# A change to a kernel

A Trainium2 kernel in raw Bass. Each change is traced through the code before it is run; then its result is given, and at the end why.

## The inputs

From the reference program:

~~~python
kernel_name = 'mk_recurrent_d1_jaxref_r4_dbd21a'
_drawn_inputs = setup_inputs
def setup_inputs(seed: int=0):
    np.random.seed(seed)
    _w = jnp.asarray
    def _L0_attn_setup():
        import jax, jax.numpy as jnp
        import numpy as np
        K_FACTOR = 0.5
        key = jax.random.key(seed)
        k1, k2, k3, k4 = jax.random.split(key, 4)
        B, S, H, I = (1, 512, 1024, 2752)
        x = jax.random.normal(k1, (B, S, H), dtype=jnp.float32)
        w_gate = jax.random.normal(k2, (I, H), dtype=jnp.float32) * 0.02
        w_up = jax.random.normal(k3, (I, H), dtype=jnp.float32) * 0.02
        w_down = jax.random.normal(k4, (H, I), dtype=jnp.float32) * 0.02
        return {'x': x, 'w_gate': w_gate, 'w_up': w_up, 'w_down': w_down}
    _L0_attn_in = _L0_attn_setup()
    def _L0_ffn_setup():
        import jax, jax.numpy as jnp
        import numpy as np
        D = 1024
        F = 2752
        B, S = (4, 512)
        key = jax.random.key(seed)
        k_x, k_g, k_u, k_d = jax.random.split(key, 4)
        scale = 0.02
        return {'x': jax.random.normal(k_x, (B, S, D), dtype=jnp.float32), 'W_gate': jax.random.normal(k_g, (F, D), dtype=jnp.float32) * scale, 'W_up': jax.random.normal(k_u, (F, D), dtype=jnp.float32) * scale, 'W_down': jax.random.normal(k_d, (D, F), dtype=jnp.float32) * scale}
    _L0_ffn_in = _L0_ffn_setup()
    _d = {'L0_attn_x': _L0_attn_in['x'], 'L0_attn_w_gate': _L0_attn_in['w_gate'], 'L0_attn_w_up': _L0_attn_in['w_up'], 'L0_attn_w_down': _L0_attn_in['w_down'], 'L0_ffn_W_gate': _L0_ffn_in['W_gate'], 'L0_ffn_W_up': _L0_ffn_in['W_up'], 'L0_ffn_W_down': _L0_ffn_in['W_down']}
    _x0 = _d['L0_attn_x']
    _d['L0_attn_x'] = jax.random.normal(jax.random.fold_in(jax.random.key(seed), 1), (4, 512, 1024), dtype=_x0.dtype)
    del _x0
    return _d
def setup_inputs(seed=0):
    import zlib
    import numpy as np
    out = dict(_drawn_inputs(seed))
    spreads = {}
    factors = {}
    for name, (base, spread) in spreads.items():
        noise = np.random.default_rng([zlib.crc32(name.encode()), seed]).standard_normal(out[name].shape)
        drawn = base * np.exp(spread * noise) if base else spread * noise
        out[name] = jnp.asarray(drawn.astype(out[name].dtype))
    for name, factor in factors.items():
        out[name] = (out[name] * factor).astype(out[name].dtype)
    return out
~~~

## The kernel

This version passes the check below. Parts that the changes do not touch are left out, as marked.

~~~python
from contextlib import ExitStack
import concourse.bass as bass
from concourse import mybir
F32 = mybir.dt.float32
F32R = mybir.dt.float32r
U32 = mybir.dt.uint32
I16 = mybir.dt.int16
BF16 = mybir.dt.bfloat16
ALU = mybir.AluOpType
ACT = mybir.ActivationFunctionType
P = 128
TOKENS = 2048
H = 1024
I = 2752
K_ZERO = int(0.5 * I)
EPS = 1e-5
TB = 512
NB = TOKENS // TB
NT = TB // P
KC = H // P
SLAB = 512
NS = I // SLAB
REST = I - NS * SLAB
SLABS = NS + 1
NJ = -(-I // P)
TAIL = I - (NJ - 1) * P
RING = 4
AHEAD = RING - 1
A_TILES = NS * KC + KC // 2
B_TILES = 2 * NJ
TILES = A_TILES + B_TILES + 2 * NJ
TURNS = TILES // RING
REST0 = NS * KC
B0 = A_TILES
BD0 = B0 + B_TILES
AD0 = BD0 + NJ
ROUNDS = 31
DVE_ROWS = 2
ACT_ROWS = NT - DVE_ROWS
PAIRS = 4
GROUPS = NJ // PAIRS
ROUNDS_FIRST = 2
ROUNDS_GROUP = 5
ROUNDS_B = ROUNDS_FIRST + ROUNDS_GROUP * GROUPS
ROUNDS_AT = (0, 1, 3, 4)
CHECK_AT = 5
MASKS_AT = (7, 10, 13, 16)
EARLY = 9
LOOP4 = NJ // 4 - 1
OUT_POOL = 3
assert TILES % RING == 0 and B0 % RING == 0 and BD0 % RING == 0 and AD0 % RING == 2
assert 2 * TAIL == P and NJ == PAIRS * GROUPS + 2 and NJ == 4 * LOOP4 + 6
assert ROUNDS_B + len(ROUNDS_AT) == ROUNDS and len(MASKS_AT) == NT
assert 4 * REST * 4 <= 4 * H and I % 2 == 0 and TOKENS % TB == 0
def width(m):
    if REST0 <= m < B0:
        return 4 * REST
    return H // 2 if BD0 - 2 <= m < BD0 else H
def build(nc, x, w_a, w_rest, w_b, w_tail, wd_b, wd_a, out):
    x_v = x.rearrange("(b t p) h -> b p t h", t=NT, p=P)
    out_v = out.rearrange("(b t p) h -> b p t h", t=NT, p=P)
    split = nc.dram_tensor("split", (TILES, P, 2, H), F32, kind="Internal").ap()
    base = -(-nc.sbuf_base // 64) * 64
    with ExitStack() as ctx:
        place = [base]
        def at(name, words_shape, dt, offset):
            return nc.alloc_sbuf_tensor_at(name, [P, *words_shape], dt, offset=offset)
        def take(nbytes):
            got = place[0]
            place[0] += -(-nbytes // 32) * 32
            assert place[0] <= nc.sbuf_usable_end, place[0]
            return got
        def sem(name):
            return ctx.enter_context(nc.semaphore(name))
        xn_at = take(2 * KC * TB * 4)
        xnT = at("xnT", [2, KC, TB], F32R, xn_at)
        hid_ring = at("hid_ring", [RING, 2, TB], F32R, xn_at)
        key_buf = at("key_buf", [NJ * TB], F32, take(NJ * TB * 4))
        keys = key_buf[:, 0:NT * I].rearrange("p (t i) -> p t i", t=NT)
        key_bits = keys.bitcast(U32)
        hid_a = key_buf[:, :].rearrange("p (j n) -> p j n", j=NJ)
        prods = at("prods", [NT, I], F32, take(NT * I * 4))
        hid_buf = at("hid_buf", [NJ * TB], F32, take(NJ * TB * 4))
        hid_b = hid_buf[:, :].rearrange("p (j n) -> p j n", j=NJ)
        silu_g = hid_buf[:, 0:NT * H].rearrange("p (t h) -> p t h", t=NT)
        x_res = hid_buf[:, NT * H:2 * NT * H].rearrange("p (t h) -> p t h", t=NT)
        ring_at = take(RING * 2 * H * 4)
        w_split = [at(f"w_split{q}", [2, H], F32R, ring_at + q * 8 * H) for q in range(RING)]
        w_hi = [w_split[q][:, 0, :] for q in range(RING)]
        w_lo = [w_split[q][:, 1, :] for q in range(RING)]
        w_raw = [at(f"w_raw{q}", [H], F32, ring_at + q * 8 * H + 4 * H) for q in range(RING)]
        ranks = at("ranks", [I], I16, take(2 * I))
        signs = at("signs", [I], BF16, take(2 * I))
        ident = at("ident", [P], F32, take(4 * P))
        def small(name, shape, dt=F32):
            n = 4
            for s in shape:
                n *= s
            return at(name, shape, dt, take(n))
        stats = small("stats", [NT, 2, 6])
        mean_var = small("mean_var", [NT, 2])
# ... lines 102 to 105 left out
        bit = small("bit", [NT], U32)
        cand = small("cand", [NT], U32)
        accept = small("accept", [NT], U32)
        ones = small("ones", [NT], U32)
        counts = small("counts", [NT])
        limits = small("limits", [NT])
        sign_sum = small("sign_sum", [NT])
        need2 = small("need2", [1])
        found_f = found[:, :].bitcast(F32)
        cand_f = cand[:, :].bitcast(F32)
        ps = ctx.enter_context(nc.psum_tensor("ps", [P, 8, TB], F32))
        landed = [sem(f"landed{q}") for q in range(RING)]
        spilled = [sem(f"spilled{q}") for q in range(RING)]
        tiles_done = sem("tiles_done")
        hi_ready = sem("hi_ready")
        lo_ready = sem("lo_ready")
        x_landed = [sem(f"x_landed{t}") for t in range(NT)]
        xres_landed = sem("xres_landed")
        ln_step = sem("ln_step")
        xn_normed = sem("xn_normed")
        xn_turned = sem("xn_turned")
        xn_hi = sem("xn_hi")
        xn_ready = sem("xn_ready")
        a_mm = sem("a_mm")
        a_silu = sem("a_silu")
# ... lines 131 to 159 left out
        def columns(buf, j):
            return buf[:, j, :] if isinstance(j, int) else buf[:, bass.ds(j, 1), :].rearrange("p o n -> p (o n)")
        @block.sync
        def _(sp):
            sp.sem_inc(tiles_done, RING)
            sp.sem_inc(stored, 16)
            def raw_source(m):
                if m < REST0:
                    return w_a[m]
                if m < B0:
                    return w_rest[m - REST0]
                if m < BD0 - 2:
                    return w_b[m - B0]
                if m < BD0:
                    return w_tail[m - (BD0 - 2)]
                return wd_b[m - BD0] if m < AD0 else wd_a[m - AD0]
            def load_raw(m):
                q = m % RING
                sp.wait_ge(tiles_done, m + 1)
                if m >= RING:
                    sp.wait_ge(spilled[q], 16 * (m // RING))
                sp.dma_start(w_raw[q][:, 0:width(m)], raw_source(m)).then_inc(landed[q], 16)
            def spill(m):
                q, w = m % RING, width(m)
                sp.wait_ge(lo_ready, m + 1)
                sp.dma_start(split[m, :, :, 0:w], w_split[q][:, :, 0:w].bitcast(F32)).then_inc(spilled[q], 16)
            def load_split(b, m, i=None):
                q, w = m % RING, width(m)
                if i is None:
                    n, src = b * TILES + m, split[m]
                else:
                    n, src = b * TILES + i * RING + m, split[bass.ds(i * RING + m, 1)].rearrange("o p s n -> (o p) s n")
                sp.wait_ge(tiles_done, n + 1)
                sp.dma_start(w_split[q][:, :, 0:w].bitcast(F32), src[:, :, 0:w]).then_inc(landed[q], 16)
            def residual(b):
                sp.wait_ge(tiles_done, b * TILES + (AD0 + 2 + RING))
                sp.dma_start(x_res, x_v[bass.ds(b, 1)].rearrange("o p t h -> (o p) t h")).then_inc(xres_landed, 16)
            def next_x(b):
                for t in range(NT):
                    sp.dma_start(prods[:, t, 0:H], x_v[bass.ds(b, 1), :, t, :].rearrange("o p h -> (o p) h")).then_inc(x_landed[t], 16)
            def store(b):
                for t in range(NT):
                    if t < OUT_POOL:
                        sp.wait_ge(out_ready, b * OUT_POOL + (t + 1))
                    else:
                        sp.wait_ge(out_last, b * (NT - OUT_POOL) + (t - OUT_POOL + 1))
                    sp.dma_start(out_v[bass.ds(b, 1), :, t, :].rearrange("o p h -> (o p) h"), x_res[:, t, :]).then_inc(stored, 16)
            for t in range(NT):
                sp.dma_start(prods[:, t, 0:H], x_v[0][:, t, :]).then_inc(x_landed[t], 16)
            load_raw(0)
            load_raw(1)
            for m in range(2, TILES):
                load_raw(m)
                spill(m - 2)
                if m == AD0 + 5:
                    residual(0)
                    next_x(1)
            spill(TILES - 2)
            spill(TILES - 1)
            for q in range(RING):
                sp.wait_ge(spilled[q], 16 * TURNS)
            for q in range(AHEAD):
                load_split(1, q)
            store(0)
            def later(b, last):
                load_split(b, AHEAD)
                with sp.Fori(1, REST0 // RING) as i:
                    for q in range(RING):
                        load_split(b, q, i)
                for m in range(REST0, B0):
                    load_split(b, m)
                with sp.Fori(0, (BD0 - RING - B0) // RING) as i:
                    for q in range(RING):
                        load_split(b, B0 + q, i)
                for m in range(BD0 - RING, BD0):
                    load_split(b, m)
                with sp.Fori(0, (AD0 + 6 - BD0) // RING) as i:
                    for q in range(RING):
                        load_split(b, BD0 + q, i)
                residual(b)
                if not last:
                    next_x(b + 1)
                with sp.Fori(0, (TILES - AD0 - 6) // RING) as i:
                    for q in range(RING):
                        load_split(b, AD0 + 6 + q, i)
                if not last:
                    for q in range(AHEAD):
                        load_split(b + 1, q)
                store(b)
            with sp.Fori(1, NB - 1) as b:
                later(b, False)
            later(NB - 1, True)
            sp.wait_ge(stored, 16 * NT * NB + 16)
        @block.tensor
        def _(pe):
            def run(b, first_block):
                def weights(m, i=0):
                    if first_block:
                        pe.wait_ge(lo_ready, i * RING + (m + 1))
                    else:
                        pe.wait_ge(landed[m % RING], (b * TURNS + i + m // RING) * 16 + 16)
                def down_tile(t, q, s, first=False, last=False):
                    hi = hid_ring[:, s, 0, t * P:(t + 1) * P]
                    lo = hid_ring[:, s, 1, t * P:(t + 1) * P]
                    passes = ((hi, w_hi[q]), (hi, w_lo[q])) if last else ((hi, w_hi[q]), (hi, w_lo[q]), (lo, w_hi[q]))
                    for n, (h, w) in enumerate(passes):
                        for half in range(2):
                            ins = pe.matmul(ps[:, 2 * t + half, :], h, w[:, half * TB:(half + 1) * TB],
                                            start=(first and n == 0), stop=(last and n == 1))
                    return ins
                def down(m, hid_n, q, s, i=0, first=False, order=range(NT), bank_free=None):
                    weights(m, i)
                    pe.wait_ge(hid_lo, hid_n + 1)
                    for t in order:
                        for semaphore, value in bank_free(t) if bank_free else ():
                            pe.wait_ge(semaphore, value)
                        ins = down_tile(t, q, s, first)
                    ins.then_inc(tiles_done, 1)
                def down_last(m, hid_n, at, mm):
                    weights(m)
                    weights(m + 1)
                    pe.wait_ge(hid_lo, hid_n + 2)
                    for t in range(NT):
                        for j in (NJ - 2, NJ - 1):
                            ins = down_tile(t, (at + j) % RING, j % RING, last=(j == NJ - 1))
                            if t == NT - 1:
                                ins.then_inc(tiles_done, 1)
                        if t < NT - 1:
                            ins.then_inc(mm, 1)
                def down_rest(at, hid_at, mm):
                    for j in range(1, RING):
                        down(at + j, b * (2 * NJ) + hid_at + j, (at + j) % RING, j)
                    with pe.Fori(1, LOOP4) as i:
                        for r in range(RING):
                            down(at + r, b * (2 * NJ) + i * RING + (hid_at + r), (at + r) % RING, r, i)
                    for j in range(LOOP4 * RING, NJ - 2):
                        down(at + j, b * (2 * NJ) + hid_at + j, (at + j) % RING, j % RING)
                    down_last(at + (NJ - 2), b * (2 * NJ) + hid_at + (NJ - 2), at, mm)
                for k in range(KC):
                    if k % (KC // 2) == 0:
                        pe.wait_ge(xn_normed, b * (2 * NT) + (k // (KC // 2) + 1) * NT)
                    pe.wait_ge(ad_free, b * NT + (k // 2 + 1))
                    for t in range(NT):
                        ins = pe.transpose(ps[:, k, t * P:(t + 1) * P], prods[:, t, k * P:(k + 1) * P], ident[:, :])
                    ins.then_inc(xn_turned, 1)
                def a_products(k, q, gate, up, first_of_slab):
                    wide = gate.stop - gate.start
                    first, last = k == 0, k == KC - 1
                    for t in range(NT):
                        if first:
                            pe.wait_ge(a_free, first_of_slab + (t + 1))
                            pe.wait_ge(xn_ready, b * KC + (2 * t + 2))
                        hi = xnT[:, 0, k, t * P:(t + 1) * P]
                        lo = xnT[:, 1, k, t * P:(t + 1) * P]
# ... lines 314 to 322 left out
                with pe.Fori(0, NS) as s:
                    for k in range(KC):
                        weights(k, s * (KC // RING))
                        a_products(k, k % RING, slice(0, SLAB), slice(SLAB, 2 * SLAB),
                                   b * (SLABS * NT) + s * NT).then_inc(tiles_done, 1)
                for k in range(KC):
                    if k % 2 == 0:
# ... lines 330 to 333 left out
                    if k % 2 == 1:
                        ins.then_inc(tiles_done, 1)
                def b_tile(q, bank, chunks, first, last):
                    for n, k in enumerate(chunks):
                        hi = w_hi[q][:, n * P:(n + 1) * P]
                        lo = w_lo[q][:, n * P:(n + 1) * P]
                        pe.matmul(ps[:, bank, :], hi, xnT[:, 0, k, :], start=(first and n == 0), stop=False)
                        pe.matmul(ps[:, bank, :], hi, xnT[:, 1, k, :], start=False, stop=False)
                        ins = pe.matmul(ps[:, bank, :], lo, xnT[:, 0, k, :], start=False, stop=(last and k == KC - 1))
                    ins.then_inc(tiles_done, 1)
                def b_chunk(i, c, tail=False):
                    pe.wait_ge(b_free, b * NJ + i * PAIRS + (c + 1))
                    pe.wait_ge(a_free, b * (SLABS * NT) + (SLABS * NT + c + 1))
                    for u in range(2):
                        m = B0 + 2 * c + u
                        weights(m, i * 2)
                        if tail:
                            b_tile(m % RING, 2 * c, range(u * KC // 2, (u + 1) * KC // 2), u == 0, u == 1)
                        else:
                            b_tile(m % RING, 2 * c + u, range(KC), True, True)
                with pe.Fori(0, GROUPS) as i:
                    for c in range(PAIRS):
                        b_chunk(i, c)
                b_chunk(GROUPS, 0)
                b_chunk(GROUPS, 1, tail=True)
                def after_b(t):
                    last_in_pair = NJ - 2 + t if t < 2 else NJ - 6 + t
                    return [(b_free, b * NJ + (PAIRS + last_in_pair + 1))]
                down(BD0, b * (2 * NJ), BD0 % RING, 0, 0, True, (2, 3, 0, 1), after_b)
                down_rest(BD0, 0, bd_mm)
                pe.wait_ge(masked, b * NT + NT)
                for j in range(NJ):
                    if j < 8:
                        pe.wait_ge(g_ready, b * NT + (j // 2 + 1))
                    elif j < NJ - 1:
                        pe.wait_ge((ha_even, ha_odd)[j % 2], b * (NJ // 2) + (j - 8) // 2 + 1)
                    if j == NJ - 2:
                        pe.wait_ge(ha_odd, b * (NJ // 2) + (j - 7) // 2 + 1)
                    rows = P if j < NJ - 1 else TAIL
                    for t in range(NT):
                        ins = pe.transpose(ps[0:rows, j % 8, t * P:(t + 1) * P], prods[:, t, j * P:j * P + rows], ident[:, :])
                    ins.then_inc(turned, 1)
                def after_turn(t):
                    turns = (NJ - 1 - 2 * t) // 8 * 4 + t + 1
                    return [(ha_even, b * (NJ // 2) + turns), (ha_odd, b * (NJ // 2) + turns)]
                down(AD0, b * (2 * NJ) + NJ, AD0 % RING, 0, 0, True, (3, 0, 1, 2), after_turn)
                down_rest(AD0, NJ, ad_mm)
            pe.wait_ge(ident_ready, 2)
            run(0, True)
            with pe.Fori(1, NB) as b:
                run(b, False)
        @block.scalar
        def _(act):
            def run(b, first_block):
                def hi(m):
                    if first_block and m < TILES:
                        q, w = m % RING, width(m)
                        act.wait_ge(landed[q], m // RING * 16 + 16)
                        act.activation(w_hi[q][:, 0:w], w_raw[q][:, 0:w], ACT.Copy).then_inc(hi_ready, 1)
                def hid_split(dst, src, rows=P):
                    act.activation(hid_ring[0:rows, dst, 0, :], src[0:rows], ACT.Copy).then_inc(hid_hi, 1)
                def count(n):
                    act.wait_ge(cand_ready, b * (ROUNDS + 1) + n + 1)
                    for t in range(DVE_ROWS, NT):
                        if t > DVE_ROWS:
                            act.wait_ge(act_counted, b * (ROUNDS * ACT_ROWS) + n * ACT_ROWS + (t - DVE_ROWS))
                        act.activation(signs[:, :], keys[:, t, :], ACT.Sign, bias=cand_f[:, t:t + 1], scale=-1.0,
                                       accum_out=counts[:, t:t + 1]).then_inc(act_counted, 1)
                for k in range(KC):
                    act.wait_ge(xn_turned, b * KC + (k + 1))
                    act.activation(xnT[:, 0, k, :], ps[:, k, :], ACT.Copy).then_inc(xn_hi, 1)
                for q in range(AHEAD):
                    hi(q)
                def silu_a(s, t, wide, last_tile):
                    if t < NT - 1:
                        act.wait_ge(a_mm, b * (SLABS * (NT - 1)) + s * (NT - 1) + (t + 1))
                    else:
                        act.wait_ge(tiles_done, last_tile + 1 + RING)
                    act.activation(keys[:, t, bass.ds(s * SLAB, wide)], ps[:, 2 * t, 0:wide], ACT.Silu).then_inc(a_silu, 1)
                if first_block:
                    for m in range(AHEAD, B0 + AHEAD):
                        if m == B0 + AHEAD - 1:
                            for t in range(NT):
                                silu_a(NS, t, REST, B0 - 1)
                        elif m <= REST0 + AHEAD and m >= KC + AHEAD - 1 and (m - AHEAD + 1) % KC == 0:
                            for t in range(NT):
                                silu_a((m - AHEAD + 1) // KC - 1, t, SLAB, m - AHEAD)
                        hi(m)
                else:
                    with act.Fori(0, NS) as s:
                        for t in range(NT):
                            silu_a(s, t, SLAB, b * TILES + s * KC + (KC - 1))
                    for t in range(NT):
                        silu_a(NS, t, REST, b * TILES + (B0 - 1))
                act.wait_ge(stored, b * (16 * NT) + 16)
                def silu_b(i, c, rows=P, tiles=1):
                    act.wait_ge(tiles_done, b * TILES + i * (2 * PAIRS) + (B0 + 2 * c + tiles + RING))
                    act.activation(columns(hid_b, i * PAIRS + c)[0:rows], ps[0:rows, 2 * c, :], ACT.Silu).then_inc(b_silu, 1)
                def group(i):
                    for c in range(PAIRS):
                        if first_block:
                            hi(B0 + 2 * (i * PAIRS + c) + 3)
                        silu_b(i, c)
                        count(i * ROUNDS_GROUP + (ROUNDS_FIRST + c + c // 3))
                        if c == 2:
                            count(i * ROUNDS_GROUP + (ROUNDS_FIRST + c + 1))
                        if first_block:
                            hi(B0 + 2 * (i * PAIRS + c) + 4)
                for n in range(ROUNDS_FIRST):
                    count(n)
                if first_block:
                    for i in range(GROUPS):
                        group(i)
                else:
                    with act.Fori(0, GROUPS) as i:
                        group(i)
                hi(BD0 - 4 + 3)
                silu_b(GROUPS, 0)
                hi(BD0)
                for j in range(AHEAD):
                    if j == 0:
                        act.wait_ge(tiles_done, b * TILES + (BD0 - 1 + RING))
                        act.wait_ge(b_free, b * NJ + (PAIRS + AHEAD))
                    if j == 2:
                        hi(BD0 + 1)
                        silu_b(GROUPS, 1, TAIL, 2)
                    hid_split(j, hid_b[:, j, :])
                hi(BD0 + 2)
                for j in range(NJ):
                    if j < NJ - 1:
                        hi(BD0 + j + 3)
                    if j + AHEAD < NJ:
                        act.wait_ge(tiles_done, b * TILES + (BD0 + j + 1 + RING))
                        if j == 0:
                            act.wait_ge(b_free, b * NJ + (NJ + PAIRS))
                        hid_split((j + AHEAD) % RING, hid_b[:, j + AHEAD, :], P if j + AHEAD < NJ - 1 else TAIL)
                    if j in ROUNDS_AT:
                        count(ROUNDS_B + ROUNDS_AT.index(j))
# ... lines 472 to 478 left out
                for t in range(NT):
                    if t < NT - 1:
                        act.wait_ge(bd_mm, b * (NT - 1) + (t + 1))
                    else:
                        act.wait_ge(tiles_done, b * TILES + (AD0 + RING))
                    act.activation(silu_g[:, t, :], ps[:, 2 * t:2 * t + 2, :], ACT.Silu).then_inc(g_ready, 1)
                for j in range(1, NJ, 2):
                    act.wait_ge(turned, b * NJ + (j + 1))
                    rows = P if j < NJ - 1 else TAIL
                    act.activation(hid_a[0:rows, j, :], ps[0:rows, j % 8, :], ACT.Copy).then_inc(ha_odd, 1)
                    c = (j - EARLY) // 4
                    if j >= EARLY and (j - EARLY) % 4 == 0 and c < AHEAD:
                        act.wait_ge((ha_even, ha_odd)[c % 2], b * (NJ // 2) + (c // 2 + 1))
                        hid_split(c, hid_a[:, c, :])
                act.wait_ge(ha_even, b * (NJ // 2) + NJ // 2)
                act.wait_ge(ha_odd, b * (NJ // 2) + NJ // 2)
                hi(AD0 + AHEAD - 1)
                for j in range(NJ):
                    if j < NJ - 1:
                        hi(AD0 + j + AHEAD)
                    if j + AHEAD < NJ:
                        act.wait_ge(tiles_done, b * TILES + (AD0 + j + 1 + RING))
                        hid_split((j + AHEAD) % RING, hid_a[:, j + AHEAD, :], P if j + AHEAD < NJ - 1 else TAIL)
            act.wait_ge(consts, 1)
            act.activation(need2[:, :], need2[:, :], ACT.Silu)
            run(0, True)
            with act.Fori(1, NB) as b:
                run(b, False)
        @block.gpsimd
        def _(pool):
            pool.memset(ident[:, :], 0.0).then_inc(ident_ready, 1)
            pool.wait_ge(ident_ready, 1)
            pool.affine_select(out=ident[:, :], in_=ident[:, :], compare_op=ALU.not_equal, fill=1.0, base=0,
                               pattern=[[-1, P]], channel_multiplier=1).then_inc(ident_ready, 1)
            for m in range(TILES):
                q, w = m % RING, width(m)
                pool.wait_ge(hi_ready, m + 1)
                pool.tensor_tensor(w_lo[q][:, 0:w], w_raw[q][:, 0:w], w_hi[q][:, 0:w].bitcast(F32),
                                   ALU.subtract).then_inc(lo_ready, 1)
            with pool.Fori(0, NB) as b:
                pool.wait_ge(xres_landed, b * 16 + 16)
                for t in range(OUT_POOL):
                    pool.wait_ge(ad_free, b * NT + (NT + t + 1))
                    pool.tensor_tensor(x_res[:, t, :], x_res[:, t, :], silu_g[:, t, :], ALU.add).then_inc(out_ready, 1)
        @block.vector
        def _(dve):
            dve.memset(need2[:, :], 0.0).then_inc(consts, 1)
            dve.memset(ones[:, :], 1)
            dve.memset(limits[:, 0:DVE_ROWS], K_ZERO - 0.5)
            dve.memset(limits[:, DVE_ROWS:NT], 2 * K_ZERO - I - 0.5).then_inc(consts, 1)
            dve.sem_inc(a_free, NT)
            dve.sem_inc(b_free, PAIRS)
            dve.sem_inc(ad_free, NT)
            dve.sem_inc(signs_used, 1)
            dve.wait_ge(consts, 2)
            NORM_STEPS = 4 + 9
            def norm_stats(n, t):
                dve.wait_ge(x_landed[t], n * 16 + 16)
                for h in range(2):
                    ins = dve.bn_stats(stats[:, t, h, :], prods[:, t, h * TB:(h + 1) * TB])
                if t == NT - 1:
                    ins.then_inc(ln_step, 1)
# ... lines 541 to 543 left out
                def step(ins):
                    done[0] += 1
                    ins.then_inc(ln_step, 1)
                    dve.wait_ge(ln_step, n * NORM_STEPS + done[0])
# ... lines 548 to 561 left out
            def norm_apply(n):
                dve.wait_ge(ln_step, n * NORM_STEPS + NORM_STEPS)
                for half in (slice(0, H // 2), slice(H // 2, H)):
                    for t in range(NT):
                        dve.tensor_scalar(prods[:, t, half], prods[:, t, half], mean_var[:, t, 0:1], rstd[:, t:t + 1],
                                          ALU.subtract, ALU.mult).then_inc(xn_normed, 1)
            ROUND_STEPS = DVE_ROWS + 3
            CHECK_STEPS = ACT_ROWS + 2
            def run(b, last_block):
                def search_round(n):
                    dve.wait_ge(cand_ready, b * (ROUNDS + 1) + n + 1)
# ... lines 573 to 581 left out
                    dve.wait_ge(sel_step, done + (DVE_ROWS + 1))
                    dve.tensor_scalar(bit[:, :], bit[:, :], 1, None, ALU.logical_shift_right).then_inc(sel_step, 1)
                    dve.copy_predicated(found[:, :], accept[:, :], cand[:, :]).then_inc(sel_step, 1)
                    dve.wait_ge(sel_step, done + ROUND_STEPS)
                    dve.tensor_tensor(cand[:, :], found[:, :], bit[:, :], ALU.bitwise_or).then_inc(cand_ready, 1)
                def hid_lo_part(s, src, n, last=False):
                    dve.wait_ge(hid_hi, n + 1)
                    if last:
                        dve.tensor_tensor(hid_ring[TAIL:P, s, 0, :], src[0:TAIL], hid_ring[0:TAIL, s, 0, :].bitcast(F32),
                                          ALU.subtract).then_inc(hid_lo, 1)
                    else:
                        dve.tensor_tensor(hid_ring[:, s, 1, :], src, hid_ring[:, s, 0, :].bitcast(F32), ALU.subtract).then_inc(hid_lo, 1)
                for k in range(KC):
                    dve.wait_ge(xn_hi, b * KC + (k + 1))
                    dve.tensor_tensor(xnT[:, 1, k, :], ps[:, k, :], xnT[:, 0, k, :].bitcast(F32), ALU.subtract).then_inc(xn_ready, 1)
                def prod_keys(s, wide):
                    cols = bass.ds(s * SLAB, wide)
                    for t in range(NT):
                        dve.wait_ge(a_silu, b * (SLABS * NT) + s * NT + (t + 1))
                        dve.tensor_tensor(prods[:, t, cols], ps[:, 2 * t + 1, 0:wide], keys[:, t, cols], ALU.mult).then_inc(a_free, 1)
                    dve.wait_ge(a_free, b * (SLABS * NT) + s * NT + 2 * NT)
                    for t in range(NT):
                        dve.tensor_scalar(key_bits[:, t, cols], key_bits[:, t, cols], 0x7FFFFFFF, None, ALU.bitwise_and).then_inc(a_key, 1)
                with dve.Fori(0, NS) as s:
                    prod_keys(s, SLAB)
# ... lines 607 to 612 left out
                dve.memset(accept[:, :], 0).then_inc(cand_ready, 1)
                def product_b(i, c, tail=False):
                    dve.wait_ge(b_silu, b * NJ + i * PAIRS + (c + 1))
                    dve.wait_ge(tiles_done, b * TILES + i * (2 * PAIRS) + (B0 + 2 * c + 2 + RING))
                    chunk = columns(hid_b, i * PAIRS + c)
                    if tail:
                        dve.tensor_tensor(chunk[0:TAIL], ps[TAIL:P, 2 * c, :], chunk[0:TAIL], ALU.mult).then_inc(b_free, 1)
                    else:
                        dve.tensor_tensor(chunk, ps[:, 2 * c + 1, :], chunk, ALU.mult).then_inc(b_free, 1)
# ... lines 622 to 629 left out
                product_b(GROUPS, 0)
                dve.wait_ge(b_free, b * NJ + (NJ - 1 + PAIRS))
                for j in range(AHEAD):
                    if j == 2:
                        product_b(GROUPS, 1, tail=True)
                        dve.wait_ge(b_free, b * NJ + (NJ + PAIRS))
                    hid_lo_part(j, hid_b[:, j, :], b * (2 * NJ) + j)
                def check_found():
                    dve.tensor_tensor(cand[:, :], found[:, :], ones[:, :], ALU.add).then_inc(chk_step, 1)
                    dve.wait_ge(chk_step, b * CHECK_STEPS + 1)
                    for t in range(DVE_ROWS, NT):
                        dve.tensor_scalar(ranks[:, :], keys[:, t, :], cand_f[:, t:t + 1], 0.0, ALU.is_lt, ALU.add,
                                          accum_out=counts[:, t:t + 1]).then_inc(chk_step, 1)
                        dve.wait_ge(chk_step, b * CHECK_STEPS + (t - DVE_ROWS + 2))
                    dve.tensor_scalar(accept[:, DVE_ROWS:NT], counts[:, DVE_ROWS:NT], K_ZERO - 0.5, None, ALU.is_le).then_inc(chk_step, 1)
                    dve.wait_ge(chk_step, b * CHECK_STEPS + CHECK_STEPS)
                    dve.memset(bit[:, :], 0)
                    dve.copy_predicated(found[:, DVE_ROWS:NT], accept[:, DVE_ROWS:NT], cand[:, DVE_ROWS:NT]).then_inc(found_ready, 1)
                def mask(t):
# ... lines 649 to 651 left out
                    dve.wait_ge(signed, b * NT + (t + 1))
                    dve.tensor_scalar(ranks[:, :], signs[:, :], 0.0, None, ALU.is_equal).then_inc(tie_step, 1)
                    dve.wait_ge(tie_step, base + 1)
                    dve.tensor_tensor_scan(ranks[:, :], ranks[:, :], ranks[:, :], 0.0, ALU.add, ALU.add).then_inc(tie_step, 1)
# ... lines 656 to 659 left out
                    if 2 * K_ZERO != I:
                        raise NotImplementedError("another share of zeros")
                    dve.tensor_scalar(ranks[:, :], ranks[:, :], need2[:, :], None, ALU.is_gt).then_inc(tie_step, 1)
                    dve.wait_ge(tie_step, base + 4)
                    dve.tensor_tensor(ranks[:, :], ranks[:, :], signs[:, :], ALU.is_gt).then_inc(tie_step, 1)
# ... lines 665 to 697 left out
                for t in range(NT):
                    if t < NT - 1:
                        dve.wait_ge(ad_mm, b * (NT - 1) + (t + 1))
                    else:
                        dve.wait_ge(tiles_done, b * TILES + (TILES + RING))
                    dve.wait_ge(g_ready, b * NT + (t + 1))
                    dve.tensor_tensor(silu_g[:, t, :], ps[:, 2 * t:2 * t + 2, :], silu_g[:, t, :], ALU.mult).then_inc(ad_free, 1)
# ... lines 705 to 715 left out
def kernel(L0_attn_x, L0_attn_w_gate, L0_attn_w_up, L0_attn_w_down, L0_ffn_W_gate, L0_ffn_W_up, L0_ffn_W_down):
# ... lines 717 to 722 left out
    w_a = np.ascontiguousarray(np.concatenate(whole, axis=3)).reshape(REST0, P, 2 * SLAB)
# ... lines 724 to 727 left out
    w_b = np.ascontiguousarray(np.stack(whole, axis=1)).reshape(B_TILES - 2, P, H)
    tail = [w[(NJ - 1) * P:].reshape(TAIL, 2, KC // 2, P).transpose(1, 3, 2, 0) for w in gate_up]
    w_tail = np.ascontiguousarray(np.stack(tail, axis=3)).reshape(2, P, H // 2)
    def down(w):
        by_feature = np.asarray(w).T
        return np.ascontiguousarray(np.concatenate([by_feature, by_feature[-TAIL:]])).reshape(NJ, P, H)
# ... lines 734 to 736 left out
    args = [nc.dram_tensor(name, a.shape, mybir.dt.from_np(a.dtype), kind="ExternalInput").ap() for name, a in arrays.items()]
    out = nc.dram_tensor("out", (TOKENS, H), F32, kind="ExternalOutput").ap()
# ... lines 739 to 742 left out
~~~

## The check

Each version is built for the chip and then run in the instruction-level simulator with its race detector on. The run must end, and the outputs must be finite and agree with the reference within bounds. A version can fail by a data race, a semaphore race, a deadlock, NaN or inf, wrong values, a read of memory that it has not written, or a refusal by the build. The simulator fills memory that was never written with NaN and refuses most reads of bytes that still belong to an earlier tile. The race detector takes semaphore waits and drains, with what follows from them, as order. Queue order serves between TensorE's matmuls and transposes, except in the row-tile case below; on another engine it does not order a compute instruction's write after an earlier compute instruction's read, whatever the distance. It also counts as data races, when nothing orders them, two engines on one PSUM bank and 32-partition quadrant, reads included; two matmuls from different row tiles of one tiling mode into one bank and quadrant; and two Pool instructions in which different Q7 cores both read or both write the same 16 partitions, the cores being counted from each operand's start partition. A wait on an engine's compute instruction covers its earlier compute instructions. Most reads of SBUF or PSUM bytes last written under another tensor's name are refused, padding included.

## Change 1, to the kernel above

~~~diff
--- before.py
+++ after.py
@@ -59,7 +59,6 @@
 def build(nc, x, w_a, w_rest, w_b, w_tail, wd_b, wd_a, out):
     x_v = x.rearrange("(b t p) h -> b p t h", t=NT, p=P)
     out_v = out.rearrange("(b t p) h -> b p t h", t=NT, p=P)
-    split = nc.dram_tensor("split", (TILES, P, 2, H), F32, kind="Internal").ap()
     base = -(-nc.sbuf_base // 64) * 64
     with ExitStack() as ctx:
         place = [base]
@@ -115,7 +114,6 @@
         cand_f = cand[:, :].bitcast(F32)
         ps = ctx.enter_context(nc.psum_tensor("ps", [P, 8, TB], F32))
         landed = [sem(f"landed{q}") for q in range(RING)]
-        spilled = [sem(f"spilled{q}") for q in range(RING)]
         tiles_done = sem("tiles_done")
         hi_ready = sem("hi_ready")
         lo_ready = sem("lo_ready")
@@ -173,24 +171,12 @@
                 if m < BD0:
                     return w_tail[m - (BD0 - 2)]
                 return wd_b[m - BD0] if m < AD0 else wd_a[m - AD0]
-            def load_raw(m):
+            def load(b, m, src, i=0):
                 q = m % RING
-                sp.wait_ge(tiles_done, m + 1)
-                if m >= RING:
-                    sp.wait_ge(spilled[q], 16 * (m // RING))
-                sp.dma_start(w_raw[q][:, 0:width(m)], raw_source(m)).then_inc(landed[q], 16)
-            def spill(m):
-                q, w = m % RING, width(m)
-                sp.wait_ge(lo_ready, m + 1)
-                sp.dma_start(split[m, :, :, 0:w], w_split[q][:, :, 0:w].bitcast(F32)).then_inc(spilled[q], 16)
-            def load_split(b, m, i=None):
-                q, w = m % RING, width(m)
-                if i is None:
-                    n, src = b * TILES + m, split[m]
-                else:
-                    n, src = b * TILES + i * RING + m, split[bass.ds(i * RING + m, 1)].rearrange("o p s n -> (o p) s n")
-                sp.wait_ge(tiles_done, n + 1)
-                sp.dma_start(w_split[q][:, :, 0:w].bitcast(F32), src[:, :, 0:w]).then_inc(landed[q], 16)
+                sp.wait_ge(tiles_done, b * TILES + i * RING + (m + 1))
+                sp.dma_start(w_raw[q][:, 0:width(m)], src).then_inc(landed[q], 16)
+            def tile(src, at):
+                return src[bass.ds(at, 1)].rearrange("o p n -> (o p) n")
             def residual(b):
                 sp.wait_ge(tiles_done, b * TILES + (AD0 + 2 + RING))
                 sp.dma_start(x_res, x_v[bass.ds(b, 1)].rearrange("o p t h -> (o p) t h")).then_inc(xres_landed, 16)
@@ -206,58 +192,39 @@
                     sp.dma_start(out_v[bass.ds(b, 1), :, t, :].rearrange("o p h -> (o p) h"), x_res[:, t, :]).then_inc(stored, 16)
             for t in range(NT):
                 sp.dma_start(prods[:, t, 0:H], x_v[0][:, t, :]).then_inc(x_landed[t], 16)
-            load_raw(0)
-            load_raw(1)
-            for m in range(2, TILES):
-                load_raw(m)
-                spill(m - 2)
-                if m == AD0 + 5:
-                    residual(0)
-                    next_x(1)
-            spill(TILES - 2)
-            spill(TILES - 1)
-            for q in range(RING):
-                sp.wait_ge(spilled[q], 16 * TURNS)
             for q in range(AHEAD):
-                load_split(1, q)
-            store(0)
-            def later(b, last):
-                load_split(b, AHEAD)
+                load(0, q, raw_source(q))
+            with sp.Fori(0, NB) as b:
+                load(b, AHEAD, raw_source(AHEAD))
                 with sp.Fori(1, REST0 // RING) as i:
                     for q in range(RING):
-                        load_split(b, q, i)
+                        load(b, q, tile(w_a, i * RING + q), i)
                 for m in range(REST0, B0):
-                    load_split(b, m)
+                    load(b, m, raw_source(m))
                 with sp.Fori(0, (BD0 - RING - B0) // RING) as i:
                     for q in range(RING):
-                        load_split(b, B0 + q, i)
+                        load(b, B0 + q, tile(w_b, i * RING + q), i)
                 for m in range(BD0 - RING, BD0):
-                    load_split(b, m)
-                with sp.Fori(0, (AD0 + 6 - BD0) // RING) as i:
+                    load(b, m, raw_source(m))
+                with sp.Fori(0, NJ // RING) as i:
                     for q in range(RING):
-                        load_split(b, BD0 + q, i)
+                        load(b, BD0 + q, tile(wd_b, i * RING + q), i)
+                for m in range(AD0 - 2, AD0 + 6):
+                    load(b, m, raw_source(m))
                 residual(b)
-                if not last:
-                    next_x(b + 1)
+                next_x((b + 1) % NB)
                 with sp.Fori(0, (TILES - AD0 - 6) // RING) as i:
                     for q in range(RING):
-                        load_split(b, AD0 + 6 + q, i)
-                if not last:
-                    for q in range(AHEAD):
-                        load_split(b + 1, q)
+                        load(b, AD0 + 6 + q, tile(wd_a, i * RING + (6 + q)), i)
+                for q in range(AHEAD):
+                    load(b + 1, q, raw_source(q))
                 store(b)
-            with sp.Fori(1, NB - 1) as b:
-                later(b, False)
-            later(NB - 1, True)
             sp.wait_ge(stored, 16 * NT * NB + 16)
         @block.tensor
         def _(pe):
-            def run(b, first_block):
+            def run(b):
                 def weights(m, i=0):
-                    if first_block:
-                        pe.wait_ge(lo_ready, i * RING + (m + 1))
-                    else:
-                        pe.wait_ge(landed[m % RING], (b * TURNS + i + m // RING) * 16 + 16)
+                    pe.wait_ge(lo_ready, b * TILES + i * RING + (m + 1))
                 def down_tile(t, q, s, first=False, last=False):
                     hi = hid_ring[:, s, 0, t * P:(t + 1) * P]
                     lo = hid_ring[:, s, 1, t * P:(t + 1) * P]
@@ -379,16 +346,15 @@
                 down(AD0, b * (2 * NJ) + NJ, AD0 % RING, 0, 0, True, (3, 0, 1, 2), after_turn)
                 down_rest(AD0, NJ, ad_mm)
             pe.wait_ge(ident_ready, 2)
-            run(0, True)
-            with pe.Fori(1, NB) as b:
-                run(b, False)
+            with pe.Fori(0, NB) as b:
+                run(b)
         @block.scalar
         def _(act):
-            def run(b, first_block):
-                def hi(m):
-                    if first_block and m < TILES:
+            def run(b):
+                def hi(m, i=0):
+                    if m < TILES:
                         q, w = m % RING, width(m)
-                        act.wait_ge(landed[q], m // RING * 16 + 16)
+                        act.wait_ge(landed[q], (b * TURNS + i + m // RING) * 16 + 16)
                         act.activation(w_hi[q][:, 0:w], w_raw[q][:, 0:w], ACT.Copy).then_inc(hi_ready, 1)
                 def hid_split(dst, src, rows=P):
                     act.activation(hid_ring[0:rows, dst, 0, :], src[0:rows], ACT.Copy).then_inc(hid_hi, 1)
@@ -410,43 +376,36 @@
                     else:
                         act.wait_ge(tiles_done, last_tile + 1 + RING)
                     act.activation(keys[:, t, bass.ds(s * SLAB, wide)], ps[:, 2 * t, 0:wide], ACT.Silu).then_inc(a_silu, 1)
-                if first_block:
-                    for m in range(AHEAD, B0 + AHEAD):
-                        if m == B0 + AHEAD - 1:
+                with act.Fori(0, NS - 1) as s:
+                    for k in range(AHEAD, KC + AHEAD):
+                        if k == KC + AHEAD - 1:
                             for t in range(NT):
-                                silu_a(NS, t, REST, B0 - 1)
-                        elif m <= REST0 + AHEAD and m >= KC + AHEAD - 1 and (m - AHEAD + 1) % KC == 0:
-                            for t in range(NT):
-                                silu_a((m - AHEAD + 1) // KC - 1, t, SLAB, m - AHEAD)
-                        hi(m)
-                else:
-                    with act.Fori(0, NS) as s:
+                                silu_a(s, t, SLAB, b * TILES + s * KC + (KC - 1))
+                        hi(k, s * (KC // RING))
+                for m in range(REST0 - KC + AHEAD, B0 + AHEAD):
+                    if m == REST0 + AHEAD - 1:
                         for t in range(NT):
-                            silu_a(s, t, SLAB, b * TILES + s * KC + (KC - 1))
-                    for t in range(NT):
-                        silu_a(NS, t, REST, b * TILES + (B0 - 1))
+                            silu_a(NS - 1, t, SLAB, b * TILES + (REST0 - 1))
+                    if m == B0 + AHEAD - 1:
+                        for t in range(NT):
+                            silu_a(NS, t, REST, b * TILES + (B0 - 1))
+                    hi(m)
                 act.wait_ge(stored, b * (16 * NT) + 16)
                 def silu_b(i, c, rows=P, tiles=1):
                     act.wait_ge(tiles_done, b * TILES + i * (2 * PAIRS) + (B0 + 2 * c + tiles + RING))
                     act.activation(columns(hid_b, i * PAIRS + c)[0:rows], ps[0:rows, 2 * c, :], ACT.Silu).then_inc(b_silu, 1)
                 def group(i):
                     for c in range(PAIRS):
-                        if first_block:
-                            hi(B0 + 2 * (i * PAIRS + c) + 3)
+                        hi(B0 + 2 * c + 3, i * (2 * PAIRS // RING))
                         silu_b(i, c)
                         count(i * ROUNDS_GROUP + (ROUNDS_FIRST + c + c // 3))
                         if c == 2:
                             count(i * ROUNDS_GROUP + (ROUNDS_FIRST + c + 1))
-                        if first_block:
-                            hi(B0 + 2 * (i * PAIRS + c) + 4)
+                        hi(B0 + 2 * c + 4, i * (2 * PAIRS // RING))
                 for n in range(ROUNDS_FIRST):
                     count(n)
-                if first_block:
-                    for i in range(GROUPS):
-                        group(i)
-                else:
-                    with act.Fori(0, GROUPS) as i:
-                        group(i)
+                with act.Fori(0, GROUPS) as i:
+                    group(i)
                 hi(BD0 - 4 + 3)
                 silu_b(GROUPS, 0)
                 hi(BD0)
@@ -501,21 +460,27 @@
                         hid_split((j + AHEAD) % RING, hid_a[:, j + AHEAD, :], P if j + AHEAD < NJ - 1 else TAIL)
             act.wait_ge(consts, 1)
             act.activation(need2[:, :], need2[:, :], ACT.Silu)
-            run(0, True)
-            with act.Fori(1, NB) as b:
-                run(b, False)
+            with act.Fori(0, NB) as b:
+                run(b)
         @block.gpsimd
         def _(pool):
             pool.memset(ident[:, :], 0.0).then_inc(ident_ready, 1)
             pool.wait_ge(ident_ready, 1)
             pool.affine_select(out=ident[:, :], in_=ident[:, :], compare_op=ALU.not_equal, fill=1.0, base=0,
                                pattern=[[-1, P]], channel_multiplier=1).then_inc(ident_ready, 1)
-            for m in range(TILES):
+            def lo(b, m, i=0):
                 q, w = m % RING, width(m)
-                pool.wait_ge(hi_ready, m + 1)
+                pool.wait_ge(hi_ready, b * TILES + i * RING + (m + 1))
                 pool.tensor_tensor(w_lo[q][:, 0:w], w_raw[q][:, 0:w], w_hi[q][:, 0:w].bitcast(F32),
                                    ALU.subtract).then_inc(lo_ready, 1)
             with pool.Fori(0, NB) as b:
+                for first, end in ((0, REST0), (B0, BD0 - RING), (BD0, TILES)):
+                    with pool.Fori(0, (end - first) // RING) as i:
+                        for q in range(RING):
+                            lo(b, first + q, i)
+                    if end < TILES:
+                        for m in range(end, end + RING):
+                            lo(b, m)
                 pool.wait_ge(xres_landed, b * 16 + 16)
                 for t in range(OUT_POOL):
                     pool.wait_ge(ad_free, b * NT + (NT + t + 1))
~~~

### Trace

1. The diff, hunk by hunk.
- The DRAM tensor `split` and the semaphores `spilled[q]` go.
- SP: `load_raw`, `spill` and `load_split` become one `load` into `w_raw[q]`, which waits on `tiles_done` and increments `landed[q]`.
- SP: one `Fori(0, NB)` loads raw tiles in every block. `next_x((b + 1) % NB)` and `load(b + 1, q)` now also run in the last block.
- PE: `weights` waits on `lo_ready` in every block.
- ACT: `hi` runs in every block, and the slab and group loops are rolled.
- Pool: `lo` moves inside the block loop, ahead of the residual adds.

2. Constants. NS=5, REST=192, NJ=22, KC=8, REST0=40, B0=44, B_TILES=44, BD0=88, AD0=110, TILES=132, TURNS=33, GROUPS=5. `width` is 768 for tiles 40..43, 512 for 86 and 87, and 1024 otherwise.

3. SP coverage. Is each tile loaded once per block, from the right source?
- Tiles 0..2 come from the prologue or the previous block's tail, and 3 comes directly.
- `Fori(1, 10)` gives 4..39 from `w_a[4i+q]`; 40..43 come directly.
- `Fori(0, 10)` gives 44..83 from `w_b[0..39]`.
- 84..87 come from `w_b[40]`, `w_b[41]`, `w_tail[0]` and `w_tail[1]`.
- `Fori(0, 5)` gives 88..107 from `wd_b[0..19]`.
- `range(108, 116)` gives `wd_b[20]`, `wd_b[21]` and `wd_a[0..5]`.
- `Fori(0, 4)` gives 116..131 from `wd_a[6..21]`; index 21 is the last of NJ=22.

Every loop base is a multiple of 4, so slot q is correct. That is 33 loads per slot per block.

4. Slot reuse without `spilled`. The global tile n waits for `tiles_done >= n+1`. With the initial `sp.sem_inc(tiles_done, RING)`, PE has then finished tile n−4, the slot's last user. PE waited on `lo_ready` for n−4, Pool waited on `hi_ready`, and ACT waited on `landed`. All earlier reads of `w_raw[q]`, `w_hi[q]` and `w_lo[q]` therefore precede the DMA. For slot reuse the `spilled` waits guarded only the spill's read, and that read is removed. Each `landed[q]` has one DMA in flight at a time.

5. Names on the aliased bytes. `w_raw[q]` overlays `w_lo[q]` at `+ 4 * H`. The DMA writes `w_raw[q][:, 0:w]`; ACT and Pool read that range under `w_raw`; Pool rewrites it under `w_split`; PE reads it under `w_split` after `lo_ready`. All use `width(m)`, so each read follows a write under its own name.

6. ACT order and values.
- `hi(0..2)` runs first.
- `Fori(0, 4)` with k=3..10 and i=2s gives tile 8s+k: 3..10 at s=0 and 27..34 at s=3. The wait turn `2s + k//4` equals tile//4; tile 34 gives 8.
- `range(35, 47)` gives 35..46 with true widths.
- `group(i)` gives 47+8i+2c and 48+8i+2c: 47..54 at i=0 and 79..86 at i=4.
- 87, 88, 89 and 90 follow, then 91..111 from `hi(BD0 + j + 3)`, 112, and 113..131. The values 132 and 133 are dropped by `m < TILES`.

The total is 132 increments per block, in tile order.

7. Width inside the rolled group. `hi(B0 + 2 * c + 4, i * (2 * PAIRS // RING))` takes `w = width(m)` from the Python value m, not from m+4i. At c=3, m=54 and w=1024. At runtime i=4 this is tile 54+32=86, in slot 54%4=2=86%4, with wait `(33b + 8 + 13)*16 + 16`, the correct turn 21. Tile 86 has width 512, since BD0−2=86. The removed code called `hi(B0 + 2 * (i * PAIRS + c) + 4)` unrolled, with m=86 and w=512. Does the new Copy read beyond what the DMA wrote? SP's `load(b, 86, ...)` writes `w_raw[2][:, 0:512]`, while ACT reads `w_raw[2][:, 0:1024]`.

8. Who last wrote columns 512..1023 of `w_raw[2]`?
- Tile 82 used slot 2 before. Its DMA wrote 0:1024 under `w_raw2`.
- Pool's `lo` for tile 82 (loop 44..83, m=46, w=1024) then wrote `w_lo[2][:, 0:1024]`, the same bytes, under `w_split2`.
- The load of 86 waits for `tiles_done >= 87`, so it comes after that write, and it renames only the first 512 columns.

ACT thus reads 2 KiB per partition last written under `w_split2` through `w_raw2`, and the check refuses such a read. It is no race: ACT's wait on `landed[2]` follows the chain of step 4 back to Pool's write. The values are finite leftovers, and PE's tail `b_tile` reads 4 chunks, columns 0:512 only. The fault is the read itself, in block 0, on every schedule. Tiles 79..85 in the same trip are rightly 1024 wide, and `hi(BD0 - 4 + 3)` has m=87, w=512.

9. Pool coverage. The loops give 0..39, then 40..43 unrolled, 44..83, then 84..87 unrolled, and 88..131 in 11 trips. The widths are right: 768 and 512 fall in the unrolled parts. The waits `b*132 + 4i + m + 1` match ACT's order, and PE's `weights` values match in turn: slab s passes i=2s, giving 8s+k+1.

10. Can anything stall before tile 86?
- At k=10, `silu_a(s, 3, ...)` waits for tile 8s+7 to be done. That needs `hi` up to 8s+7, and `hi(8s+9)` has already been issued.
- `hi(8s+3..8s+9)` needs PE past 8s+5. PE's k=0 needs `a_free` from slab s−1, whose Silu ran in the previous trip.
- The REST Silu precedes `hi(46)` and needs only tile 43.
- In `group`, `hi(47+2c+8i)` needs tile 43+2c+8i done, which belongs to the previous chunk.

No cycle appears. The DVE side of `count` lies in `search_round`, whose lines are partly left out and are not judged here.

11. Block boundary. Pool's adds follow `lo` of tile 131 and wait on `ad_free`, which needs PE's tile 131 and nothing later from Pool. SP's `load(b + 1, 0..2)` needs tiles 128..130 done, then `store(b)` waits on `out_ready`. ACT's next `hi(0..2)` follows `xn_turned`, and Pool reaches `lo(b+1, 0)` after its adds. That chain closes.

12. Last block extras. `next_x(0)` rewrites `prods[:, t, 0:H]` behind the wait inside `residual`, with each `x_landed[t]` getting a fifth increment. Three extra raw loads land in slots whose users have finished. No printed line waits for these DMAs at the end. The DVE handling of the last block is left out. Any effect would come long after step 8. Whether the builder takes `(b + 1) % NB` on a loop register is not settled by a printed line, and the Trainium skill does not say.

13. Weighing. The over-wide read at tile 86 is certain on every schedule and arrives in block 0, group trip 4, with no earlier stall or race found. The unwaited DMAs of the last block come later, and a build refusal of the register modulo is only possible. The forecast is a refused read of `w_raw[2][:, 512:1024]`, bytes that still belong to `w_split2`.

Verdict before the run: it reads memory that it has not written, or goes out of bounds (chance of passing: 5 in 100).

### Result

The version read memory that it had not written, or went out of bounds.

~~~text
RuntimeError: Attempt to read data for sbuf tensor w_raw2_60 (id: 17) accessed memory that's potentially conflicting with
  - w_split2_56 (line 66, 
~~~

## Trying a fix

Steps 7 and 8 found it: `w_raw2_60` is `w_raw[2]`, read too wide at tile 86; `w_split2_56`, id unprinted before the cut, holds columns 512..1023. Id 17 is the read tensor's. The last trip needs `width(86)`; no other printed rolled loop crosses a width.

~~~diff
--- before.py
+++ after.py
@@ -353,4 +353,6 @@
             def run(b):
                 def hi(m, i=0):
+                    if isinstance(i, int):
+                        m, i = m + i * RING, 0
                     if m < TILES:
                         q, w = m % RING, width(m)
@@ -405,6 +407,7 @@
                 for n in range(ROUNDS_FIRST):
                     count(n)
-                with act.Fori(0, GROUPS) as i:
+                with act.Fori(0, GROUPS - 1) as i:
                     group(i)
+                group(GROUPS - 1)
                 hi(BD0 - 4 + 3)
                 silu_b(GROUPS, 0)
~~~

Rolled trips 0 to 3 reach tile 78, all 1024 wide. The peeled `group(4)` folds its Python offset into `m`, so tile 86 reads 512 columns; slot 2, turn 21 and the 132 increments stay. `silu_b` and `count` took Python numbers before. The remaining risk is what the first fault hid: the later blocks, and the last block's unwaited loads with likely unused `x_landed` counts. They look ordered, so passing is likelier than not. Chance of passing: 80 in 100.

The patched version passed the check.

The pass confirms that tile 86's Copy was the refused read; the patched version was not run on a chip. It is a cure: the Copy now covers only the 512 loaded columns, and no wait is added. It gives up rolling the last ACT group trip. By the code neither hunk would do without the other, though none was run alone. Giving `hi` an explicit width in that trip is another place to mend.

## Why change 1 failed

The deciding rule is the check's: most reads of SBUF or PSUM bytes last written under another tensor's name are refused, this Copy's read among them. A width computed from a loop's base index must therefore fit the true tile on every trip. Before the change, block 0 ran `group(i)` unrolled with a Python `i`, and later blocks skipped `hi`.

By the code only the checker objects (chip: not run). The wait on `landed[2]` orders the read after Pool's write, and the tail `b_tile` reads only columns 0..511 of `w_hi[2]`, never the surplus.

The trace in hindsight. Steps 7 and 8 decided it, and their numbers recount. Step 5 is false in "All use `width(m)`, so each read follows a write under its own name": the rolled call took the width of tile 54, as step 7 then found without naming step 5. The runs settle that the builder takes `(b + 1) % NB` and that no stall precedes tile 86; step 10 had left `search_round` unjudged. The patched version keeps the last block's extra DMAs from step 12, which rested partly on left-out DVE lines, so the check accepts them.

To carry over. When an unrolled loop becomes a `Fori`, list every value still computed in Python from the base index, such as `width(m)`, and compare it with the true tile on every trip, the last included. Where two tensor names alias a ring slot, check that each reader's width stays within what was last written under its name.
